# A change to a kernel

A Trainium2 kernel in raw Bass. Each change is traced through the code before it is run; then its result is given, and at the end why.

## The inputs

The reference program's inputs, by name, type and shape:

~~~text
x: float32 [4, 256, 256]
ctx_512: float32 [4, 256, 64]
g_xattn: float32 [1]
g_ffn: float32 [1]
L0_xattn_W0: float32 [8, 64, 32]
L0_xattn_a_self0: float32 [8, 32]
L0_xattn_a_neigh0: float32 [8, 32]
L0_xattn_b0: float32 [8, 32]
L0_xattn_W1: float32 [8, 256, 32]
L0_xattn_a_self1: float32 [8, 32]
L0_xattn_a_neigh1: float32 [8, 32]
L0_xattn_b1: float32 [8, 32]
L0_ffn_Wg1: float32 [8, 256]
L0_ffn_Wg2: float32 [8, 8]
L0_ffn_Wup: float32 [8, 128, 256]
L0_ffn_bup: float32 [8, 128]
L0_ffn_Wdown: float32 [8, 256, 128]
L0_ffn_bdown: float32 [8, 256]
~~~

## The kernel

This version passes the check below. Parts that the changes do not touch are left out, as marked.

~~~python
from contextlib import ExitStack
import numpy as np
import concourse.bass as bass
from concourse import mybir
ALU = mybir.AluOpType
ACT = mybir.ActivationFunctionType
AX = mybir.AxisListType
F32 = mybir.dt.float32
F32R = mybir.dt.float32r
BF16 = mybir.dt.bfloat16
I32 = mybir.dt.int32
U32 = mybir.dt.uint32
P = 128
B, N, D = 4, 256, 256
FIN = 64
H, FO = 8, 32
E, HE = 8, 128
T = B * N
NT = T // P
C = N // P
STEPS = B * E
PICK_LAG = 8
DOWN_LAG = PICK_LAG + 2
SILU_SLOTS = PICK_LAG + 1
HID_SLOTS = 3
WQ = 4
EQ = E // WQ
EPS = 1e-5
MASK = 1e10
LRELU = 0.2
PK_W0, PK_B0, PK_GATE, PK_BUP, PK_WG1, PK_WG2 = 0, 256, 258, 260, 268, 284
PK = PK_WG2 + E * E
def build(nc, x, ctx_in, ctx_t, small, w1, bias_2, b0_r, b1_r, wup, wdown, bdown_2, check_w, avec, out):
    with ExitStack() as stack:
        def sb(name, shape, dt=F32):
            return stack.enter_context(nc.sbuf_tensor(name, shape, dt))
        def sem(name):
            return stack.enter_context(nc.semaphore(name))
# ... lines 39 to 75 left out
        h1 = sb("h1", [P, B, C, N])
        h1_hi, h1_lo = sb("h1_hi", [P, B, C, N], F32R), sb("h1_lo", [P, B, C, N], F32R)
# ... lines 78 to 117 left out
        def slots(t):
            flat = t.rearrange("p b c n -> p (b c n)") if len(t.shape) == 4 else t.rearrange("p a b -> p (a b)")
            return [flat[:, k * C * N:(k + 1) * C * N].rearrange("p (c n) -> p c n", c=C) for k in range(4)]
        gz, gexp, pr, alpha_t = slots(elu_exp[:])
        sc, sc2, alpha, gh = slots(h1[:])
        feat, fprod, gh_t, spare_slot = slots(out_sb[:])
        mask, a01_bc, a23_bc, b_bc = slots(xn[:])
# ... lines 125 to 136 left out
        bank = stack.enter_context(nc.psum_tensor("bank", [P, 8, 512], F32))
        TURN, ONCE, TWICE, FEAT0, FEAT1 = (2, 0, 2, 0), 4, 5, (6, 7, 6, 7), (1, 3, 6, 7)
        XT, ROUTE, UP, PICK, DOWN = 0, 2, (4, 5), (1, 3), (6, 7)
        x_in = [sem(f"x_in{b}") for b in range(B)]
        ctx_ld, small_ld, w1_ld, bias_ld, wup_ld, wdown_ld, bdown_ld, check_ld = (
            sem(n) for n in ("ctx_ld", "small_ld", "w1_ld", "bias_ld", "wup_ld", "wdown_ld", "bdown_ld", "check_ld"))
        raw_zero, ident_bf_rdy, ident_rdy, pick_raw, pick_rdy, consts_rdy, ones_r_rdy, gates_rdy, bias_zero = (
            sem(n) for n in ("raw_zero", "ident_bf_rdy", "ident_rdy", "pick_raw", "pick_rdy", "consts_rdy", "ones_r_rdy",
                             "gates_rdy", "bias_zero"))
        ctx_hi_rdy, ctx_lo_rdy, w0_hi_rdy, w0_lo_rdy, w1_hi_rdy, w1_lo_rdy, wup_hi_rdy, wup_lo_rdy = (
            sem(n) for n in ("ctx_hi_rdy", "ctx_lo_rdy", "w0_hi_rdy", "w0_lo_rdy", "w1_hi_rdy", "w1_lo_rdy", "wup_hi_rdy",
                             "wup_lo_rdy"))
        wdown_hi_rdy, wdown_lo_rdy, bdown_hi_rdy, bdown_lo_rdy, wg1_hi_rdy, wg1_lo_rdy, bias_hi_rdy, bias_rdy = (
            sem(n) for n in ("wdown_hi_rdy", "wdown_lo_rdy", "bdown_hi_rdy", "bdown_lo_rdy", "wg1_hi_rdy", "wg1_lo_rdy",
                             "bias_hi_rdy", "bias_rdy"))
        top_rdy, onehot_rdy, turn_mm, onehot_t_rdy, once_mm, once_rdy, twice_mm, twice_rdy = (
            sem(n) for n in ("top_rdy", "onehot_rdy", "turn_mm", "onehot_t_rdy", "once_mm", "once_rdy", "twice_mm",
                             "twice_rdy"))
        feat0_mm, neg0_rdy, exp0_rdy, h1_rdy, h1_hi_rdy, h1_lo_rdy = (
            sem(n) for n in ("feat0_mm", "neg0_rdy", "exp0_rdy", "h1_rdy", "h1_hi_rdy", "h1_lo_rdy"))
        feat1_mm, neg1_rdy, exp1_rdy, elu1_rdy, xa_rdy = (
            sem(n) for n in ("feat1_mm", "neg1_rdy", "exp1_rdy", "elu1_rdy", "xa_rdy"))
        peaks_part, peaks_rdy, peaks_all_rdy, check_step, xsq_rdy, flag_step, good_rdy, flag_rdy = (
            sem(n) for n in ("peaks_part", "peaks_rdy", "peaks_all_rdy", "check_step", "xsq_rdy", "flag_step", "good_rdy",
                             "flag_rdy"))
        stat_rdy, mv_rdy, veps_rdy, rstd_rdy, xn_rdy, xt_mm, xt_hi_rdy, xt_lo_rdy = (
            sem(n) for n in ("stat_rdy", "mv_rdy", "veps_rdy", "rstd_rdy", "xn_rdy", "xt_mm", "xt_hi_rdy", "xt_lo_rdy"))
        gate_mm, gate_in_rdy, gate_h_rdy, logit_step, ldiff_rdy, lidx_rdy, lth_rdy, score_step, score_rdy, score_mm, score_t_rdy = (
            sem(n) for n in ("gate_mm", "gate_in_rdy", "gate_h_rdy", "logit_step", "ldiff_rdy", "lidx_rdy", "lth_rdy",
                             "score_step", "score_rdy", "score_mm", "score_t_rdy"))
        up_mm, pick_mm, silu_rdy, hid_rdy, hid_hi_rdy, hid_lo_rdy, down_mm, out_rdy, stored = (
            sem(n) for n in ("up_mm", "pick_mm", "silu_rdy", "hid_rdy", "hid_hi_rdy", "hid_lo_rdy", "down_mm", "out_rdy",
                             "stored"))
        g_bc_ld, g_graph_ld, g_stat, g_mv, g_vec, g_sqrt, g_feat_mm, g_feat, g_diag, g_row_mm, g_max, g_exp = (
            sem(n) for n in ("g_bc_ld", "g_graph_ld", "g_stat", "g_mv", "g_vec", "g_sqrt", "g_feat_mm", "g_feat", "g_diag",
                             "g_row_mm", "g_max", "g_exp"))
        g_alpha, g_alpha_mm, g_alpha_t, g_out_mm, g_z, g_neg, g_zexp, g_h, g_h_mm, g_h_t, g_xa = (
            sem(n) for n in ("g_alpha", "g_alpha_mm", "g_alpha_t", "g_out_mm", "g_z", "g_neg", "g_zexp", "g_h", "g_h_mm",
                             "g_h_t", "g_xa"))
        block = stack.enter_context(nc.Block())
        VEC_HEAD = 5
        VEC_LAYER = 4 + H * VEC_HEAD
        VEC_GRAPH = 6 + 2 * VEC_LAYER
        LOGIT_STEPS = 2 + C
        SCORE_STEPS = 9
        def pair(b):
            return slice(C * b, C * b + C)
        def turned_bank(b):
            return bank[:, TURN[b], 0:N].bitcast(BF16).rearrange("p (c n) -> p c n", c=C)
        def both(k):
            return bank[:, k, :].rearrange("p (c n) -> p c n", c=C)
        def quarter(q):
            return slice(q * EQ * HE, (q + 1) * EQ * HE), slice(q * EQ, (q + 1) * EQ)
        def on_general(eng, body):
            eng.wait_ge(flag_rdy, 1)
            v = eng.value_load(flag[0:1, 0:1])
            with eng.If(v != 0):
                body()
            with eng.Else():
                eng.wait_ge(flag_rdy, 1)
            eng.wait_ge(flag_rdy, 1)
        @block.sync
        def _(sp):
            def load_x(b):
                sp.dma_start(x_sb[:, pair(b), :], x[b].rearrange("(c p) d -> p c d", p=P)).then_inc(x_in[b], 16)
            load_x(0)
            load_x(1)
            sp.dma_start(small_sb[:], small).then_inc(small_ld, 16)
            sp.wait_ge(bias_zero, 1)
            sp.dma_start(bias_sb[0:33:32, :, :], bias_2).then_inc(bias_ld, 16)
            load_x(2)
            load_x(3)
            sp.dma_start(w1_sb[:], w1).then_inc(w1_ld, 16)
            sp.dma_start(wup_sb[:], wup).then_inc(wup_ld, 16)
            sp.dma_start(wdown_sb[:], wdown).then_inc(wdown_ld, 16)
            sp.dma_start(bdown_sb[:], bdown_2).then_inc(bdown_ld, 16)
            sp.dma_start(check_sb[:], check_w).then_inc(check_ld, 16)
            sp.dma_start(a_sb[:], avec.rearrange("k h o -> h k o")).then_inc(check_ld, 16)
            def store(run):
                for b in range(B):
                    sp.wait_ge(out_rdy, NT * run + C * (b + 1))
                    sp.dma_start(out[b].rearrange("(c p) d -> p c d", p=P), out_sb[:, pair(b), :]).then_inc(stored, 16)
                sp.wait_ge(stored, 16 * B * (run + 1))
            store(0)
            def general():
                sp.dma_start(b_bc[:, 0, :], b0_r.broadcast_to([P, H * FO])).then_inc(g_bc_ld, 16)
                sp.dma_start(b_bc[:, 1, :], b1_r.broadcast_to([P, H * FO])).then_inc(g_bc_ld, 16)
                for k in range(4):
                    sp.dma_start(a_bc[k][:, 0, :], avec[k].rearrange("h o -> (h o)").rearrange("(a n) -> a n", a=1)
                                 .broadcast_to([P, H * FO])).then_inc(g_bc_ld, 16)
                with sp.Fori(0, B) as b:
                    sp.wait_ge(g_xa, b + 1)
                    sp.dma_start(ctxt_b, ctx_t[:, bass.ds(b * N, N)]).then_inc(g_graph_ld, 16)
                store(1)
            on_general(sp, general)
        def row_power(pool, run, b):
            nb = run * B + b
            pool.wait_ge(mv_rdy, (nb + 1) * C)
            nc.gpsimd.tensor_scalar(veps[:, pair(b)], mv[:, pair(b), 1], EPS, None, ALU.add).then_inc(veps_rdy, 1)
            pool.wait_ge(veps_rdy, nb + 1)
            nc.gpsimd.tensor_tensor(rstd[:, pair(b)], veps[:, pair(b)], powers[:, 0:C], ALU.pow).then_inc(rstd_rdy, 1)
        def scores(pool, run, b):
            nb = run * B + b
            r = pair(b)
            done = [nb * SCORE_STEPS]
            def link(ins, chained=True):
                done[0] += 1
                ins.then_inc(score_step, 1)
                if chained:
                    pool.wait_ge(score_step, done[0])
            pool.wait_ge(lidx_rdy, C * (nb + 1))
            link(nc.gpsimd.tensor_copy(lidx_f[:, r, 0:2], lidx[:, r, 0:2]))
            pool.wait_ge(lth_rdy, nb + 1)
            link(nc.gpsimd.tensor_scalar(prob[:, 0, r], lth[:, r], 0.5, 0.5, ALU.mult, ALU.add), False)
            link(nc.gpsimd.tensor_scalar(prob[:, 1, r], lth[:, r], -0.5, 0.5, ALU.mult, ALU.add))
            for k in range(2):
                for t in range(C * b, C * b + C):
                    link(nc.gpsimd.tensor_scalar(hit[:, k, t, :], expert_no[:], lidx_f[:, t, k:k + 1], prob[:, k, t:t + 1],
                                                 ALU.is_equal, ALU.mult), k == 1 and t == C * b + C - 1)
            link(nc.gpsimd.tensor_tensor(score[:, r, :], hit[:, 0, r, :], hit[:, 1, r, :], ALU.add))
            link(nc.gpsimd.tensor_copy(score_hi[:, r, :], score[:, r, :]))
            if run >= 1:
                pool.wait_ge(score_mm, run * B)
            nc.gpsimd.tensor_copy(score_parts[:, r, 0:E], score_hi[:, r, :].bitcast(F32)).then_inc(score_rdy, 1)
            nc.gpsimd.tensor_tensor(score_parts[:, r, E:2 * E], score[:, r, :], score_hi[:, r, :].bitcast(F32),
                                    ALU.subtract).then_inc(score_rdy, 1)
            assert done[0] == (nb + 1) * SCORE_STEPS
        @block.gpsimd
        def _(pool):
            nc.gpsimd.memset(ident_bf[:], 0.0).then_inc(raw_zero, 1)
            nc.gpsimd.memset(pick_f, 0.0).then_inc(raw_zero, 1)
            nc.gpsimd.memset(ident[:], 0.0).then_inc(raw_zero, 1)
            pool.wait_ge(raw_zero, 1)
            nc.gpsimd.affine_select(out=ident_bf[:], in_=ident_bf[:], compare_op=ALU.not_equal, fill=1.0, base=0,
                                    pattern=[[-1, P]], channel_multiplier=1).then_inc(ident_bf_rdy, 1)
            pool.wait_ge(raw_zero, 3)
            nc.gpsimd.affine_select(out=ident[:], in_=ident[:], compare_op=ALU.not_equal, fill=1.0, base=0,
                                    pattern=[[-1, P]], channel_multiplier=1).then_inc(ident_rdy, 1)
            nc.gpsimd.affine_select(out=pick_f, in_=pick_f, compare_op=ALU.not_equal, fill=1.0, base=0,
                                    pattern=[[-1, E], [0, P]], channel_multiplier=1).then_inc(pick_raw, 1)
            pool.wait_ge(pick_raw, 1)
            nc.gpsimd.affine_select(out=pick_f, in_=pick_f, compare_op=ALU.not_equal, fill=1.0, base=-E,
                                    pattern=[[-1, E], [0, P]], channel_multiplier=1).then_inc(pick_raw, 1)
            nc.gpsimd.iota(expert_no[:], pattern=[[1, E]], base=0, channel_multiplier=0,
                           allow_small_or_imprecise_dtypes=True).then_inc(consts_rdy, 1)
            nc.gpsimd.memset(ones[:], 1.0).then_inc(consts_rdy, 1)
            nc.gpsimd.memset(powers[:, 0:NT], -0.5).then_inc(consts_rdy, 1)
            nc.gpsimd.memset(powers[:, NT:2 * NT], 0.5).then_inc(consts_rdy, 1)
            pool.wait_ge(consts_rdy, 4)
            for t in range(C * (B - 1), NT):
                pool.wait_ge(top_rdy, t + 1)
                nc.gpsimd.tensor_scalar(onehot[:, t, :], x_sb[:, t, :], top[:, t, 0:1], None, ALU.is_equal).then_inc(onehot_rdy, 1)
            pool.wait_ge(w1_hi_rdy, 1)
            nc.gpsimd.tensor_tensor(w1_lo[:], w1_sb[:], w1_hi[:].bitcast(F32), ALU.subtract).then_inc(w1_lo_rdy, 1)
            def wup_part(q):
                cols, _ = quarter(q)
                pool.wait_ge(wup_hi_rdy, q + 1)
                nc.gpsimd.tensor_tensor(wup_lo[:, :, cols], wup_sb[:, :, cols], wup_hi[:, :, cols].bitcast(F32),
                                        ALU.subtract).then_inc(wup_lo_rdy, 1)
            def wdown_part(q):
                _, es = quarter(q)
                pool.wait_ge(wdown_hi_rdy, q + 1)
                nc.gpsimd.tensor_tensor(wdown_lo[:, es, :], wdown_sb[:, es, :], wdown_hi[:, es, :].bitcast(F32),
                                        ALU.subtract).then_inc(wdown_lo_rdy, 1)
            wup_part(0)
            wup_part(1)
            row_power(pool, 0, 0)
            wup_part(2)
            wup_part(3)
            row_power(pool, 0, 1)
            wdown_part(0)
            scores(pool, 0, 0)
            wdown_part(1)
            row_power(pool, 0, 2)
            wdown_part(2)
            wdown_part(3)
            row_power(pool, 0, 3)
            scores(pool, 0, 1)
            done = [0]
            def link(ins):
                done[0] += 1
                ins.then_inc(check_step, 1)
                pool.wait_ge(check_step, done[0])
            def tt(o, a, b, op):
                link(nc.gpsimd.tensor_tensor(o, a, b, op))
            def ts(o, a, *rest):
                link(nc.gpsimd.tensor_scalar(o, a, *rest))
            def check_bound():
                pool.wait_ge(peaks_rdy, 1)
                nc.gpsimd.partition_all_reduce(peaks_all[:], peaks[:], P, bass.bass_isa.ReduceOp.max).then_inc(peaks_all_rdy, 1)
                pool.wait_ge(peaks_all_rdy, 1)
                cmax, c0, c1, as0, an0, as1, an1, b0max = (peaks_all[:, k:k + 1] for k in range(8))
# ... lines 329 to 339 left out
            def check_rows():
                pool.wait_ge(xsq_rdy, NT)
                ts(rms[:], xsq[:], 1.0 / D, EPS, ALU.mult, ALU.add)
                tt(rms[:], rms[:], powers[:, NT:2 * NT], ALU.pow)
                tt(lead[:], top[:, :, 0], top[:, :, 1], ALU.subtract)
                ts(size[:], top[:, :, 0], -1.0, 0.0, ALU.mult, ALU.max)
                ts(good[:], top[:, :, 0], 0.0, None, ALU.max)
# ... lines 347 to 350 left out
                tt(need[:], need[:], size[:], ALU.add)
                tt(lead[:], lead[:], need[:], ALU.subtract)
                ts(good[:], lead[:], 0.0, None, ALU.is_gt)
                nc.gpsimd.partition_all_reduce(good_all[:], good[:], P, bass.bass_isa.ReduceOp.add).then_inc(good_rdy, 1)
            check_bound()
            scores(pool, 0, 2)
            check_rows()
            scores(pool, 0, 3)
            def general():
                for b in range(B):
                    row_power(pool, 1, b)
                for b in range(B):
                    scores(pool, 1, b)
            on_general(pool, general)
        def act_xt(act, run, b):
            act.wait_ge(xt_mm, run * B + b + 1)
            nc.scalar.copy(xt_hi[:, b, :, :], both(XT)).then_inc(xt_hi_rdy, 1)
        def act_gate(act, run, b):
            act.wait_ge(gate_in_rdy, run * B + b + 1)
            nc.scalar.activation(gate_h[:, pair(b), :], gate_in[:, pair(b), :], ACT.Tanh).then_inc(gate_h_rdy, 1)
        def act_diff(act, run, b):
            act.wait_ge(ldiff_rdy, run * B + b + 1)
            nc.scalar.activation(lth[:, pair(b)], ldiff[:, pair(b)], ACT.Tanh, scale=0.5).then_inc(lth_rdy, 1)
        def act_silu(act, run, k):
            n = run * STEPS + k
            act.wait_ge(up_mm, n + 1)
            if n >= SILU_SLOTS:
                act.wait_ge(hid_rdy, n - SILU_SLOTS + 1)
            nc.scalar.activation(act_out[:, n % SILU_SLOTS, :], bank[:, UP[n % 2], 0:N], ACT.Silu,
                                 bias=bup_sb[:, k % E:k % E + 1]).then_inc(silu_rdy, 1)
        def act_hid(act, run, k):
            n = run * STEPS + k
            act.wait_ge(hid_rdy, n + 1)
            if n >= HID_SLOTS:
                act.wait_ge(down_mm, n - HID_SLOTS + 1)
            nc.scalar.copy(hid_hi[:, n % HID_SLOTS, :], hid[:, n % 2, :]).then_inc(hid_hi_rdy, 1)
        def act_experts(act, run):
            for i in range(STEPS + PICK_LAG):
                b, e = i // E, i % E
                if i < STEPS:
                    act_silu(act, run, i)
                    if b >= 1 and e == 1:
                        act_gate(act, run, b)
                    if b >= 1 and e == 2:
                        act_diff(act, run, b)
                if i >= PICK_LAG:
                    act_hid(act, run, i - PICK_LAG)
                if e == 4 and b + 1 < B:
                    act_xt(act, run, b + 1)
                if run == 0 and 12 <= i < 12 + NT:
                    t = i - 12
                    nc.scalar.activation(out_sq(t), x_sb[:, t, :], ACT.Square, accum_out=xsq[:, t:t + 1]).then_inc(xsq_rdy, 1)
        def out_sq(t):
            return h1[:, t // 2, t % 2, :]
        @block.scalar
        def _(act):
            act.dma_start(ctx_sb[:], ctx_in).then_inc(ctx_ld, 16)
            nc.scalar.preload_act_table(ACT.Exp)
            act.wait_ge(ctx_ld, 16)
            nc.scalar.copy(ctx_parts[:, :, 0:FIN], ctx_sb[:]).then_inc(ctx_hi_rdy, 1)
            def turned(b):
                act.wait_ge(turn_mm, b + 1)
                nc.scalar.copy(onehot_t[:, b, :, :], turned_bank(b)).then_inc(onehot_t_rdy, 1)
            def once_copy(b):
                act.wait_ge(once_mm, b + 1)
                nc.scalar.copy(once[:, b, :, :], bank[:, ONCE, 0:N].rearrange("p (c n) -> p c n", c=C)).then_inc(once_rdy, 1)
            def twice_copy(b):
                act.wait_ge(twice_mm, b + 1)
                nc.scalar.copy(twice[:, b, :], bank[:, TWICE, 0:N]).then_inc(twice_rdy, 1)
            def exp0(b):
                act.wait_ge(feat0_mm, b + 1)
                nc.scalar.activation(elu_exp[:, b, :, :], both(FEAT0[b]), ACT.Relu, scale=-1.0).then_inc(neg0_rdy, 1)
                act.wait_ge(neg0_rdy, b + 1)
                nc.scalar.activation(elu_exp[:, b, :, :], elu_exp[:, b, :, :], ACT.Exp, scale=-1.0).then_inc(exp0_rdy, 1)
            def h1_part(b):
                act.wait_ge(h1_rdy, b + 1)
                nc.scalar.copy(h1_hi[:, b, :, :], h1[:, b, :, :]).then_inc(h1_hi_rdy, 1)
            def exp1(b):
                act.wait_ge(feat1_mm, b + 1)
                nc.scalar.activation(elu_exp[:, b, :, :], both(FEAT1[b]), ACT.Relu, scale=-1.0).then_inc(neg1_rdy, 1)
                act.wait_ge(neg1_rdy, b + 1)
                nc.scalar.activation(elu_exp[:, b, :, :], elu_exp[:, b, :, :], ACT.Exp, scale=-1.0).then_inc(exp1_rdy, 1)
            def wup_part(q):
                cols, _ = quarter(q)
                act.wait_ge(wup_ld, 16)
                nc.scalar.copy(wup_hi[:, :, cols], wup_sb[:, :, cols]).then_inc(wup_hi_rdy, 1)
            def wdown_part(q):
                _, es = quarter(q)
                act.wait_ge(wdown_ld, 16)
                nc.scalar.copy(wdown_hi[:, es, :], wdown_sb[:, es, :]).then_inc(wdown_hi_rdy, 1)
# ... lines 441 to 445 left out
            nc.scalar.copy(bias_parts[:], bias_sb[:]).then_inc(bias_hi_rdy, 1)
            turned(1)
            twice_copy(0)
            nc.scalar.activation(gates[:], small_sb[:, PK_GATE:PK_BUP], ACT.Tanh).then_inc(gates_rdy, 1)
            turned(2)
            once_copy(1)
            act.wait_ge(w1_ld, 16)
            nc.scalar.copy(w1_hi[:], w1_sb[:]).then_inc(w1_hi_rdy, 1)
            exp0(0)
            twice_copy(1)
            once_copy(2)
            turned(3)
            wup_part(0)
            h1_part(0)
            exp0(1)
            twice_copy(2)
            once_copy(3)
            wup_part(1)
            h1_part(1)
            exp1(0)
            twice_copy(3)
            exp0(2)
            wup_part(2)
            exp1(1)
            h1_part(2)
            exp0(3)
            wup_part(3)
            wdown_part(0)
            h1_part(3)
            exp1(2)
            act_xt(act, 0, 0)
            wdown_part(1)
            exp1(3)
            act_gate(act, 0, 0)
            wdown_part(2)
            act_diff(act, 0, 0)
            wdown_part(3)
            act_experts(act, 0)
            def general():
                with act.Fori(0, B) as b:
                    act.wait_ge(g_vec, b * VEC_GRAPH + 1)
                    nc.scalar.activation(grstd[:], gve[:], ACT.Sqrt).then_inc(g_sqrt, 1)
                    for l in range(2):
                        act.wait_ge(g_feat_mm, b * 2 + (l + 1))
                        nc.scalar.copy(feat, bank[:, 0, :]).then_inc(g_feat, 1)
                        with act.Fori(0, H) as h:
                            turn = b * (2 * H) + h + (l * H + 1)
                            act.wait_ge(g_max, turn)
                            for c in range(C):
                                nc.scalar.activation(pr[:, c, :], sc2[:, c, :], ACT.Exp, bias=nmax[:, c:c + 1],
                                                     accum_out=psum_p[:, c:c + 1]).then_inc(g_exp, 1)
                            act.wait_ge(g_alpha_mm, turn)
                            nc.scalar.copy(alpha_t, bank[:, 2, :]).then_inc(g_alpha_t, 1)
                        act.wait_ge(g_z, b * 2 + (l + 1))
                        nc.scalar.activation(gneg, gz, ACT.Relu, scale=-1.0).then_inc(g_neg, 1)
                        act.wait_ge(g_neg, b * 2 + (l + 1))
                        nc.scalar.activation(gexp, gneg, ACT.Exp, scale=-1.0).then_inc(g_zexp, 1)
                        if l == 0:
                            act.wait_ge(g_h_mm, b + 1)
                            nc.scalar.copy(gh_t, bank[:, 4, :]).then_inc(g_h_t, 1)
                act_xt(act, 1, 0)
                act_gate(act, 1, 0)
                act_diff(act, 1, 0)
                act_experts(act, 1)
            on_general(act, general)
        def pe_xt(pe, run, b):
            nb = run * B + b
            if nb == 0:
                pe.wait_ge(ident_rdy, 1)
            else:
                pe.wait_ge(xt_lo_rdy, nb)
            pe.wait_ge(xn_rdy, C * (nb + 1))
            for c in range(C):
                for t in range(C):
                    mm = nc.tensor.transpose(both(XT)[:, c, t * P:(t + 1) * P], xn[:, C * b + t, c * P:(c + 1) * P], ident[:])
            mm.then_inc(xt_mm, 1)
        def pe_gate(pe, run, b):
            nb = run * B + b
            if nb == 0:
                pe.wait_ge(wg1_lo_rdy, 1)
            else:
                pe.wait_ge(score_t_rdy, nb)
            pe.wait_ge(xt_lo_rdy, nb + 1)
            for t in range(C):
                dst = bank[:, ROUTE, t * 2 * E:(t + 1) * 2 * E]
                for c in range(C):
                    nc.tensor.matmul(dst, xt_hi[:, b, c, t * P:(t + 1) * P], wg1_parts[:, c, :], start=(c == 0), stop=False)
                    mm = nc.tensor.matmul(dst, xt_lo[:, b, c, t * P:(t + 1) * P], wg1_parts[:, c, :],
                                          start=False, stop=(c == C - 1))
            mm.then_inc(gate_mm, 1)
        def pe_score(pe, run, b):
            pe.wait_ge(score_rdy, 2 * (run * B + b + 1))
            for t in range(C):
                mm = nc.tensor.transpose(bank[0:2 * E, ROUTE, t * P:(t + 1) * P], score_parts[:, C * b + t, :], ident[:])
            mm.then_inc(score_mm, 1)
        def pe_up(pe, run, k):
# ... lines 542 to 544 left out
            if n >= 2:
                pe.wait_ge(silu_rdy, n - 1)
            if n < E and n % EQ == 0:
                pe.wait_ge(wup_lo_rdy, n // EQ + 1)
            dst = bank[:, UP[n % 2], 0:N]
# ... lines 550 to 566 left out
        def pe_down(pe, run, k):
            n = run * STEPS + k
            b, e = k // E, k % E
            nb = run * B + b
            if n == 0:
                pe.wait_ge(bdown_lo_rdy, 1)
            if n < E and n % EQ == 0:
                pe.wait_ge(wdown_lo_rdy, n // EQ + 1)
            if e == 0 and nb < 2:
                pe.wait_ge(elu1_rdy, 3 + nb)
            if e == 0 and nb >= 2:
                pe.wait_ge(out_rdy, (nb - 1) * C)
            pe.wait_ge(hid_hi_rdy, n + 1)
            pe.wait_ge(hid_lo_rdy, n + 1)
            for t in range(C):
                dst = bank[:, DOWN[b % 2], t * D:(t + 1) * D]
                part = slice(t * P, (t + 1) * P)
                if e == 0:
                    nc.tensor.matmul(dst, score_t[:, b, part], bdown_hi[:], start=(t == 0), stop=False, skip_group_check=True)
                    nc.tensor.matmul(dst, score_t[:, b, part], bdown_lo[:], start=False, stop=False, skip_group_check=True)
                nc.tensor.matmul(dst, hid_hi[:, n % HID_SLOTS, part], wdown_hi[:, e, :], start=False, stop=False, skip_group_check=True)
                nc.tensor.matmul(dst, hid_hi[:, n % HID_SLOTS, part], wdown_lo[:, e, :], start=False, stop=False, skip_group_check=True)
                mm = nc.tensor.matmul(dst, hid_lo[:, n % HID_SLOTS, part], wdown_hi[:, e, :], start=False,
                                      stop=(e == E - 1), skip_group_check=True)
            mm.then_inc(down_mm, 1)
        def pe_experts(pe, run):
            for i in range(STEPS + DOWN_LAG):
                b, e = i // E, i % E
                if i < STEPS:
                    pe_up(pe, run, i)
                if PICK_LAG <= i < STEPS + PICK_LAG:
                    pe_pick(pe, run, i - PICK_LAG)
                if i >= DOWN_LAG:
                    pe_down(pe, run, i - DOWN_LAG)
                if e == 4 and b + 1 < B:
                    pe_xt(pe, run, b + 1)
                if e == 6 and b < B:
                    pe_score(pe, run, b)
                if e == 7 and b + 1 < B:
                    pe_gate(pe, run, b + 1)
        @block.tensor
        def _(pe):
            def turn(b):
                if b == 0:
                    pe.wait_ge(ident_bf_rdy, 1)
                if b >= 2:
                    pe.wait_ge(onehot_t_rdy, b - 1)
                pe.wait_ge(onehot_rdy, C * (b + 1))
                for i in range(C):
# ... lines 616 to 619 left out
            def once_part(b):
                if b == 0:
                    pe.wait_ge(ctx_lo_rdy, 1)
                else:
                    pe.wait_ge(once_rdy, b)
                pe.wait_ge(onehot_t_rdy, b + 1)
# ... lines 626 to 630 left out
            def twice_part(b):
                if b >= 1:
                    pe.wait_ge(twice_rdy, b)
                pe.wait_ge(once_rdy, b + 1)
                for j in range(C):
                    mm = nc.tensor.matmul(bank[:, TWICE, 0:N], once[:, b, j, :], onehot_t[:, b, j, :],
                                          start=(j == 0), stop=(j == C - 1))
                mm.then_inc(twice_mm, 1)
            def feat0(b):
# ... lines 640 to 643 left out
                if b >= 2:
                    pe.wait_ge(h1_rdy, b - 1)
                pe.wait_ge(twice_rdy, b + 1)
                for c in range(C):
                    dst = bank[:, FEAT0[b], c * N:(c + 1) * N]
                    nc.tensor.matmul(dst, bias_parts[:, 0, c * P:(c + 1) * P], ones_r[:], start=True, stop=False)
                    nc.tensor.matmul(dst, w0_hi[:, c * P:(c + 1) * P], twice[:, b, :], start=False, stop=False)
                    mm = nc.tensor.matmul(dst, w0_lo[:, c * P:(c + 1) * P], twice[:, b, :], start=False, stop=True)
                mm.then_inc(feat0_mm, 1)
            def feat1(b):
                if b == 0:
                    pe.wait_ge(w1_lo_rdy, 1)
                pe.wait_ge(h1_lo_rdy, b + 1)
                for t in range(C):
                    dst = bank[:, FEAT1[b], t * D:(t + 1) * D]
                    nc.tensor.matmul(dst, ones_r[:, 0:P], bias_parts[:, 1, :], start=True, stop=False)
                    for c in range(C):
                        rows = slice(t * P, (t + 1) * P)
                        nc.tensor.matmul(dst, h1_hi[:, b, c, rows], w1_hi[:, c, :], start=False, stop=False)
                        nc.tensor.matmul(dst, h1_hi[:, b, c, rows], w1_lo[:, c, :], start=False, stop=False)
                        mm = nc.tensor.matmul(dst, h1_lo[:, b, c, rows], w1_hi[:, c, :], start=False, stop=(c == C - 1))
                mm.then_inc(feat1_mm, 1)
            turn(0)
            once_part(0)
            turn(1)
# ... lines 669 to 688 left out
            def general():
                with pe.Fori(0, B) as b:
                    for l in range(2):
                        if l == 0:
                            pe.wait_ge(g_graph_ld, b * 16 + 16)
                        else:
                            pe.wait_ge(g_h_t, b + 1)
                        for j in range(C):
                            dst = bank[:, 0, j * D:(j + 1) * D]
                            if l == 0:
                                mm = nc.tensor.matmul(dst, ctxt_b[:, j * P:(j + 1) * P], w0_sb[0:FIN, :], start=True, stop=True)
                            else:
                                for c in range(C):
                                    mm = nc.tensor.matmul(dst, gh_t[:, c, j * P:(j + 1) * P], w1_sb[:, c, :],
                                                          start=(c == 0), stop=(c == C - 1))
                        mm.then_inc(g_feat_mm, 1)
                        with pe.Fori(0, H) as h:
                            turn = b * (2 * H) + h + (l * H + 1)
                            pe.wait_ge(g_diag, turn)
                            for j in range(C):
                                mm = nc.tensor.matmul(bank[:, 1, j * P:(j + 1) * P], ones[:], diag[:, j, :],
                                                      start=True, stop=True)
                            mm.then_inc(g_row_mm, 1)
                            pe.wait_ge(g_alpha, turn * 2)
                            for i in range(C):
                                for j in range(C):
                                    mm = nc.tensor.transpose(bank[:, 2, j * N + i * P:j * N + (i + 1) * P],
                                                             alpha[:, i, j * P:(j + 1) * P], ident[:])
                            mm.then_inc(g_alpha_mm, 1)
                            pe.wait_ge(g_alpha_t, turn)
                            for i in range(C):
                                for j in range(C):
                                    mm = nc.tensor.matmul(bank[:, 3, bass.ds(h * FO + i * D, FO)],
                                                          alpha_t[:, j, i * P:(i + 1) * P],
                                                          feat[:, j, bass.ds(h * FO, FO)],
                                                          start=(j == 0), stop=(j == C - 1))
                            mm.then_inc(g_out_mm, 1)
                        if l == 0:
                            pe.wait_ge(g_h, b * 2 + 1)
                            for i in range(C):
                                for c in range(C):
                                    mm = nc.tensor.transpose(bank[:, 4, c * N + i * P:c * N + (i + 1) * P],
                                                             gh[:, i, c * P:(c + 1) * P], ident[:])
                            mm.then_inc(g_h_mm, 1)
                pe_xt(pe, 1, 0)
                pe_gate(pe, 1, 0)
                pe_experts(pe, 1)
            on_general(pe, general)
        def dve_stats(dve, run, b):
            for t in range(C * b, C * b + C):
                nc.vector.bn_stats(stat[:, t, :], xa[:, t, :]).then_inc(stat_rdy, 1)
            for t in range(C * b, C * b + C):
                dve.wait_ge(stat_rdy, NT * run + t + 1)
                nc.vector.bn_aggr(mv[:, t, :], stat[:, t, :]).then_inc(mv_rdy, 1)
        def dve_norm(dve, run, b):
            dve.wait_ge(rstd_rdy, run * B + b + 1)
            for t in range(C * b, C * b + C):
                nc.vector.tensor_scalar(xn[:, t, :], xa[:, t, :], mv[:, t, 0:1], rstd[:, t:t + 1],
                                        ALU.subtract, ALU.mult).then_inc(xn_rdy, 1)
        def dve_xt(dve, run, b):
            dve.wait_ge(xt_hi_rdy, run * B + b + 1)
            nc.vector.tensor_tensor(xt_lo[:, b, :, :], both(XT), xt_hi[:, b, :, :].bitcast(F32), ALU.subtract).then_inc(xt_lo_rdy, 1)
        def dve_gate_sum(dve, run, b):
            dve.wait_ge(gate_mm, run * B + b + 1)
            nc.vector.tensor_reduce(gate_in[:, pair(b), :],
                                    bank[:, ROUTE, 0:C * 2 * E].rearrange("p (t k e) -> p t e k", t=C, k=2),
                                    AX.X, ALU.add).then_inc(gate_in_rdy, 1)
        def dve_logits(dve, run, b):
            nb = run * B + b
            r = pair(b)
            done = [nb * LOGIT_STEPS]
            def link(ins, chained=True):
                done[0] += 1
                ins.then_inc(logit_step, 1)
                if chained:
                    dve.wait_ge(logit_step, done[0])
            dve.wait_ge(gate_h_rdy, nb + 1)
            link(nc.vector.tensor_tensor(gate_prod[:],
                                         gate_h[:, r, :].rearrange("p t (a k) -> p t a k", a=1).broadcast_to([P, C, E, E]),
                                         wg2_sb.rearrange("p (a e) k -> p a e k", a=1).broadcast_to([P, C, E, E]), ALU.mult))
            link(nc.vector.tensor_reduce(logits[:, r, :], gate_prod[:], AX.X, ALU.add))
            for t in range(C * b, C * b + C):
                link(nc.vector.max(ltop[:, t, :], logits[:, t, :]), t == C * b + C - 1)
            nc.vector.tensor_tensor(ldiff[:, r], ltop[:, r, 0], ltop[:, r, 1], ALU.subtract).then_inc(ldiff_rdy, 1)
            for t in range(C * b, C * b + C):
                nc.vector.max_index(lidx[:, t, :], ltop[:, t, :], logits[:, t, :]).then_inc(lidx_rdy, 1)
            assert done[0] == (nb + 1) * LOGIT_STEPS
        def dve_scores(dve, run, b):
            dve.wait_ge(score_mm, run * B + b + 1)
            nc.vector.tensor_copy(score_t[:, b, :], bank[0:2 * E, ROUTE, 0:N]).then_inc(score_t_rdy, 1)
# ... lines 779 to 787 left out
        def dve_weigh_lo(dve, run, k):
            n = run * STEPS + k
            dve.wait_ge(hid_hi_rdy, n + 1)
            if n >= HID_SLOTS:
                dve.wait_ge(down_mm, n - HID_SLOTS + 1)
            nc.vector.tensor_tensor(hid_lo[:, n % HID_SLOTS, :], hid[:, n % 2, :], hid_hi[:, n % HID_SLOTS, :].bitcast(F32),
                                    ALU.subtract).then_inc(hid_lo_rdy, 1)
        def dve_finish(dve, run, b):
            dve.wait_ge(down_mm, (run * B + b + 1) * E)
            if run == 1 and b == 0:
                dve.wait_ge(stored, 16 * B)
            for t in range(C):
                nc.vector.scalar_tensor_tensor(out=out_sb[:, C * b + t, :], in0=bank[:, DOWN[b % 2], t * D:(t + 1) * D],
                                               scalar=gates[:, 1:2], in1=xa[:, C * b + t, :],
                                               op0=ALU.mult, op1=ALU.add).then_inc(out_rdy, 1)
        def dve_experts(dve, run, extra):
            for i in range(STEPS + PICK_LAG + 1):
                b, e = i // E, i % E
                if e == 0 and 1 <= b < B:
                    dve_gate_sum(dve, run, b)
                if PICK_LAG <= i < STEPS + PICK_LAG:
                    dve_weigh(dve, run, i - PICK_LAG)
                if i > PICK_LAG:
                    dve_weigh_lo(dve, run, i - PICK_LAG - 1)
                if e == 1 and 1 <= b < B:
                    dve_logits(dve, run, b)
                for step in extra.get(i, ()):
                    step()
                if e == 3 and b >= 2:
                    dve_finish(dve, run, b - 2)
                if e == 5 and b + 1 < B:
                    dve_xt(dve, run, b + 1)
                if e == 6 and b + 2 < B:
                    dve_norm(dve, run, b + 2)
                if e == 7 and b < B:
                    dve_scores(dve, run, b)
            dve_finish(dve, run, B - 1)
        @block.vector
        def _(dve):
            nc.vector.memset(bias_sb[:], 0.0).then_inc(bias_zero, 1)
            nc.vector.memset(ones_r[:].bitcast(F32), 1.0).then_inc(ones_r_rdy, 1)
            nc.vector.memset(peaks[:], 0.0).then_inc(peaks_part, 1)
            def rows_top(b):
                dve.wait_ge(x_in[b], 16)
                for t in range(C * b, C * b + C):
                    nc.vector.max(top[:, t, :], x_sb[:, t, :]).then_inc(top_rdy, 1)
                for t in range(C * b, C * b + C if b < B - 1 else C * b):
                    dve.wait_ge(top_rdy, t + 1)
                    nc.vector.tensor_scalar(onehot[:, t, :], x_sb[:, t, :], top[:, t, 0:1], None,
                                            ALU.is_equal).then_inc(onehot_rdy, 1)
            def elu0(b):
                dve.wait_ge(exp0_rdy, b + 1)
                nc.vector.scalar_tensor_tensor(out=h1[:, b, :, :], in0=elu_exp[:, b, :, :], scalar=-1.0,
                                               in1=both(FEAT0[b]), op0=ALU.add, op1=ALU.max).then_inc(h1_rdy, 1)
            def elu0_lo(b):
                dve.wait_ge(h1_hi_rdy, b + 1)
                nc.vector.tensor_tensor(h1_lo[:, b, :, :], h1[:, b, :, :], h1_hi[:, b, :, :].bitcast(F32),
                                        ALU.subtract).then_inc(h1_lo_rdy, 1)
            def elu1(b):
                dve.wait_ge(exp1_rdy, b + 1)
                nc.vector.scalar_tensor_tensor(out=elu_exp[:, b, :, :], in0=elu_exp[:, b, :, :], scalar=-1.0,
                                               in1=both(FEAT1[b]), op0=ALU.add, op1=ALU.max).then_inc(elu1_rdy, 1)
            def gated(b):
                dve.wait_ge(elu1_rdy, b + 1)
                if b == 0:
                    dve.wait_ge(gates_rdy, 1)
                nc.vector.scalar_tensor_tensor(out=xa[:, pair(b), :], in0=elu_exp[:, b, :, :], scalar=gates[:, 0:1],
                                               in1=x_sb[:, pair(b), :], op0=ALU.mult, op1=ALU.add).then_inc(xa_rdy, 1)
            def stats(b):
                dve.wait_ge(xa_rdy, b + 1)
                dve_stats(dve, 0, b)
            rows_top(0)
            dve.wait_ge(ctx_hi_rdy, 1)
            nc.vector.tensor_tensor(ctx_parts[:, :, FIN:2 * FIN], ctx_sb[:], ctx_parts[:, :, 0:FIN].bitcast(F32),
                                    ALU.subtract).then_inc(ctx_lo_rdy, 1)
            rows_top(1)
            dve.wait_ge(small_ld, 16)
            dve.wait_ge(w0_hi_rdy, 1)
            nc.vector.tensor_tensor(w0_lo[:], w0_sb, w0_hi[:].bitcast(F32), ALU.subtract).then_inc(w0_lo_rdy, 1)
            dve.wait_ge(bias_hi_rdy, 1)
            nc.vector.tensor_tensor(bias_parts[32:33, :, :], bias_sb[32:33, :, :], bias_parts[32:33, :, :].bitcast(F32),
                                    ALU.subtract).then_inc(bias_rdy, 1)
            rows_top(2)
            rows_top(3)
            nc.vector.tensor_copy(wg1_parts[:, :, 0:E], wg1_sb).then_inc(wg1_hi_rdy, 1)
            dve.wait_ge(wg1_hi_rdy, 1)
            nc.vector.tensor_tensor(wg1_parts[:, :, E:2 * E], wg1_sb, wg1_parts[:, :, 0:E].bitcast(F32),
                                    ALU.subtract).then_inc(wg1_lo_rdy, 1)
            dve.wait_ge(pick_raw, 2)
            nc.vector.tensor_copy(pick[:], pick_f).then_inc(pick_rdy, 1)
            elu0(0)
            elu0_lo(0)
            elu0(1)
            dve.wait_ge(bdown_ld, 16)
            nc.vector.tensor_copy(bdown_hi[:], bdown_sb[:]).then_inc(bdown_hi_rdy, 1)
            elu0_lo(1)
            dve.wait_ge(bdown_hi_rdy, 1)
            nc.vector.tensor_tensor(bdown_lo[:], bdown_sb[:], bdown_hi[:].bitcast(F32), ALU.subtract).then_inc(bdown_lo_rdy, 1)
            elu1(0)
            gated(0)
            elu0(2)
            stats(0)
            elu1(1)
            elu0_lo(2)
            dve_norm(dve, 0, 0)
            elu0(3)
            gated(1)
            elu0_lo(3)
            stats(1)
            elu1(2)
            dve_xt(dve, 0, 0)
            gated(2)
            dve_norm(dve, 0, 1)
            dve_gate_sum(dve, 0, 0)
            elu1(3)
            dve_logits(dve, 0, 0)
            def check_peaks():
                w0t = check_sb[:, 0:C * FIN].rearrange("p (c k) -> p c k", c=C)
                w1t = check_sb[:, C * FIN:].rearrange("p (c k) -> p c k", c=C)
                dve.wait_ge(check_ld, 32)
                dve.wait_ge(peaks_part, 1)
                nc.vector.tensor_reduce(peaks[:, 0:1], ctx_sb[:], AX.XY, ALU.max, apply_absolute_value=True).then_inc(peaks_part, 1)
                nc.vector.tensor_reduce(colsum[:, 0:2], w0t, AX.X, ALU.add, apply_absolute_value=True).then_inc(peaks_part, 1)
                nc.vector.tensor_reduce(colsum[:, 2:4], w1t, AX.X, ALU.add, apply_absolute_value=True).then_inc(peaks_part, 1)
                nc.vector.tensor_reduce(peaks[0:H, 3:7], a_sb[:], AX.X, ALU.add, apply_absolute_value=True).then_inc(peaks_part, 1)
                nc.vector.tensor_reduce(peaks[:, 7:8], b0_sb, AX.X, ALU.max, apply_absolute_value=True).then_inc(peaks_part, 1)
                dve.wait_ge(peaks_part, 6)
                nc.vector.tensor_reduce(peaks[:, 1:3], colsum[:].rearrange("p (k c) -> p k c", c=2), AX.X, ALU.max
                                        ).then_inc(peaks_rdy, 1)
            def check_flag():
                dve.wait_ge(good_rdy, 1)
                nc.vector.tensor_reduce(flag_f[:], good_all[:], AX.X, ALU.min).then_inc(flag_step, 1)
                dve.wait_ge(flag_step, 1)
                nc.vector.tensor_scalar(flag_f[:], flag_f[:], float(P), None, ALU.is_lt).then_inc(flag_step, 1)
                dve.wait_ge(flag_step, 2)
                nc.vector.tensor_copy(flag[:], flag_f[:]).then_inc(flag_rdy, 1)
            dve_experts(dve, 0, {0: [lambda: stats(2)], 1: [lambda: gated(3)], 2: [lambda: stats(3)], 20: [check_peaks],
                                 STEPS: [check_flag]})
            def general():
                nc.vector.memset(nmax[:], 0.0).then_inc(g_xa, 1)
                for t in range(NT):
                    nc.vector.bn_stats(xstat[:, t, :], x_sb[:, t, :]).then_inc(g_stat, 1)
                for t in range(NT):
                    dve.wait_ge(g_stat, t + 1)
                    nc.vector.bn_aggr(xmv[:, t, :], xstat[:, t, :]).then_inc(g_mv, 1)
                dve.wait_ge(g_mv, NT)
                with dve.Fori(0, B) as b:
                    def link(ins, base):
                        ins.then_inc(g_vec, 1)
                        dve.wait_ge(g_vec, base)
# ... lines 938 to 941 left out
                    for c in range(C):
                        rows = x_sb[:, bass.ds(b * C + c, 1), :].rearrange("p a n -> p (a n)")
                        link(nc.vector.tensor_scalar(mask[:, c, :], rows, xmv[:, bass.ds(b * C + c, 1), 0],
                                                     grstd[:, c:c + 1], ALU.subtract, ALU.mult), g0 + (3 + c))
                    link(nc.vector.tensor_scalar(mask, mask, -1.0, 1.0, ALU.mult, ALU.add), g0 + 5)
                    link(nc.vector.tensor_scalar(mask, mask, -MASK, None, ALU.mult), g0 + 6)
# ... lines 948 to 998 left out
_OUT = ("out", (B, N, D))
def kernel(x, ctx_512, g_xattn, g_ffn, L0_xattn_W0, L0_xattn_a_self0, L0_xattn_a_neigh0, L0_xattn_b0, L0_xattn_W1,
# ... lines 1001 to 1004 left out
    def a(v):
        return np.asarray(v)
    def by_partition(v):
        return v.reshape(-1, P, v.shape[-1]).transpose(1, 0, 2).reshape(P, -1)
# ... lines 1009 to 1038 left out
    for name, v in arrays.items():
        feed[f"in_{name}"] = np.ascontiguousarray(v)
        args.append(nc.dram_tensor(f"in_{name}", v.shape, mybir.dt.from_np(v.dtype), kind="ExternalInput").ap())
    args.append(nc.dram_tensor(_OUT[0], _OUT[1], F32, kind="ExternalOutput").ap())
# ... lines 1043 to 1050 left out
~~~

## The check

Each version is built for the chip and then run in the instruction-level simulator with its race detector on. The run must end, and the outputs must be finite and agree with the reference within bounds. A version can fail by a data race, a semaphore race, a deadlock, NaN or inf, wrong values, a read of memory that it has not written, or a refusal by the build. The simulator fills memory that was never written with NaN and refuses most reads of bytes that still belong to an earlier tile. The race detector takes semaphore waits and drains, with what follows from them, as order. Queue order serves between TensorE's matmuls and transposes, except in the row-tile case below; on another engine it does not order a compute instruction's write after an earlier compute instruction's read, whatever the distance. It also counts as data races, when nothing orders them, two engines on one PSUM bank and 32-partition quadrant, reads included; two matmuls from different row tiles of one tiling mode into one bank and quadrant; and two Pool instructions in which different Q7 cores both read or both write the same 16 partitions, the cores being counted from each operand's start partition. A wait on an engine's compute instruction covers its earlier compute instructions. Most reads of SBUF or PSUM bytes last written under another tensor's name are refused, padding included.

## Change 1, to the kernel above

~~~diff
--- before.py
+++ after.py
@@ -152,8 +152,8 @@
         top_rdy, onehot_rdy, turn_mm, onehot_t_rdy, once_mm, once_rdy, twice_mm, twice_rdy = (
             sem(n) for n in ("top_rdy", "onehot_rdy", "turn_mm", "onehot_t_rdy", "once_mm", "once_rdy", "twice_mm",
                              "twice_rdy"))
-        feat0_mm, neg0_rdy, exp0_rdy, h1_rdy, h1_hi_rdy, h1_lo_rdy = (
-            sem(n) for n in ("feat0_mm", "neg0_rdy", "exp0_rdy", "h1_rdy", "h1_hi_rdy", "h1_lo_rdy"))
+        feat0_mm, neg0_rdy, exp0_rdy, h1_rdy, h1_hi_rdy, h1_lo_rdy, h1_lo2_rdy = (
+            sem(n) for n in ("feat0_mm", "neg0_rdy", "exp0_rdy", "h1_rdy", "h1_hi_rdy", "h1_lo_rdy", "h1_lo2_rdy"))
         feat1_mm, neg1_rdy, exp1_rdy, elu1_rdy, xa_rdy = (
             sem(n) for n in ("feat1_mm", "neg1_rdy", "exp1_rdy", "elu1_rdy", "xa_rdy"))
         peaks_part, peaks_rdy, peaks_all_rdy, check_step, xsq_rdy, flag_step, good_rdy, flag_rdy = (
@@ -301,16 +301,19 @@
             wup_part(0)
             wup_part(1)
             row_power(pool, 0, 0)
+            pool.wait_ge(h1_hi_rdy, 3)
+            nc.gpsimd.tensor_tensor(h1_lo[:, 2, :, :], h1[:, 2, :, :], h1_hi[:, 2, :, :].bitcast(F32),
+                                    ALU.subtract).then_inc(h1_lo2_rdy, 1)
             wup_part(2)
+            row_power(pool, 0, 1)
             wup_part(3)
-            row_power(pool, 0, 1)
+            scores(pool, 0, 0)
+            row_power(pool, 0, 2)
             wdown_part(0)
-            scores(pool, 0, 0)
             wdown_part(1)
-            row_power(pool, 0, 2)
+            row_power(pool, 0, 3)
             wdown_part(2)
             wdown_part(3)
-            row_power(pool, 0, 3)
             scores(pool, 0, 1)
             done = [0]
             def link(ins):
@@ -384,15 +387,17 @@
             if n >= HID_SLOTS:
                 act.wait_ge(down_mm, n - HID_SLOTS + 1)
             nc.scalar.copy(hid_hi[:, n % HID_SLOTS, :], hid[:, n % 2, :]).then_inc(hid_hi_rdy, 1)
-        def act_experts(act, run):
+        def act_experts(act, run, extra):
             for i in range(STEPS + PICK_LAG):
                 b, e = i // E, i % E
                 if i < STEPS:
                     act_silu(act, run, i)
                     if b >= 1 and e == 1:
                         act_gate(act, run, b)
-                    if b >= 1 and e == 2:
+                    if e == 1 + min(b, 1):
                         act_diff(act, run, b)
+                for step in extra.get(i, ()):
+                    step()
                 if i >= PICK_LAG:
                     act_hid(act, run, i - PICK_LAG)
                 if e == 4 and b + 1 < B:
@@ -455,32 +460,28 @@
             twice_copy(1)
             once_copy(2)
             turned(3)
-            wup_part(0)
             h1_part(0)
             exp0(1)
             twice_copy(2)
             once_copy(3)
+            wup_part(0)
+            h1_part(1)
             wup_part(1)
-            h1_part(1)
             exp1(0)
             twice_copy(3)
             exp0(2)
-            wup_part(2)
             exp1(1)
             h1_part(2)
             exp0(3)
-            wup_part(3)
-            wdown_part(0)
+            wup_part(2)
             h1_part(3)
             exp1(2)
             act_xt(act, 0, 0)
-            wdown_part(1)
+            wup_part(3)
+            wdown_part(0)
             exp1(3)
             act_gate(act, 0, 0)
-            wdown_part(2)
-            act_diff(act, 0, 0)
-            wdown_part(3)
-            act_experts(act, 0)
+            act_experts(act, 0, {2: [lambda: wdown_part(1)], 4: [lambda: wdown_part(2)], 6: [lambda: wdown_part(3)]})
             def general():
                 with act.Fori(0, B) as b:
                     act.wait_ge(g_vec, b * VEC_GRAPH + 1)
@@ -505,8 +506,7 @@
                             nc.scalar.copy(gh_t, bank[:, 4, :]).then_inc(g_h_t, 1)
                 act_xt(act, 1, 0)
                 act_gate(act, 1, 0)
-                act_diff(act, 1, 0)
-                act_experts(act, 1)
+                act_experts(act, 1, {})
             on_general(act, general)
         def pe_xt(pe, run, b):
             nb = run * B + b
@@ -600,7 +600,7 @@
                     pe_down(pe, run, i - DOWN_LAG)
                 if e == 4 and b + 1 < B:
                     pe_xt(pe, run, b + 1)
-                if e == 6 and b < B:
+                if e == 5 and b < B:
                     pe_score(pe, run, b)
                 if e == 7 and b + 1 < B:
                     pe_gate(pe, run, b + 1)
@@ -653,7 +653,10 @@
             def feat1(b):
                 if b == 0:
                     pe.wait_ge(w1_lo_rdy, 1)
-                pe.wait_ge(h1_lo_rdy, b + 1)
+                if b == 2:
+                    pe.wait_ge(h1_lo2_rdy, 1)
+                else:
+                    pe.wait_ge(h1_lo_rdy, b + 1 - b // 3)
                 for t in range(C):
                     dst = bank[:, FEAT1[b], t * D:(t + 1) * D]
                     nc.tensor.matmul(dst, ones_r[:, 0:P], bias_parts[:, 1, :], start=True, stop=False)
@@ -817,10 +820,10 @@
                     dve_finish(dve, run, b - 2)
                 if e == 5 and b + 1 < B:
                     dve_xt(dve, run, b + 1)
-                if e == 6 and b + 2 < B:
+                if e == 6 and b < B:
+                    dve_scores(dve, run, b)
+                if e == 7 and b + 2 < B:
                     dve_norm(dve, run, b + 2)
-                if e == 7 and b < B:
-                    dve_scores(dve, run, b)
             dve_finish(dve, run, B - 1)
         @block.vector
         def _(dve):
@@ -864,10 +867,10 @@
             dve.wait_ge(small_ld, 16)
             dve.wait_ge(w0_hi_rdy, 1)
             nc.vector.tensor_tensor(w0_lo[:], w0_sb, w0_hi[:].bitcast(F32), ALU.subtract).then_inc(w0_lo_rdy, 1)
+            rows_top(2)
             dve.wait_ge(bias_hi_rdy, 1)
             nc.vector.tensor_tensor(bias_parts[32:33, :, :], bias_sb[32:33, :, :], bias_parts[32:33, :, :].bitcast(F32),
                                     ALU.subtract).then_inc(bias_rdy, 1)
-            rows_top(2)
             rows_top(3)
             nc.vector.tensor_copy(wg1_parts[:, :, 0:E], wg1_sb).then_inc(wg1_hi_rdy, 1)
             dve.wait_ge(wg1_hi_rdy, 1)
@@ -888,19 +891,18 @@
             elu0(2)
             stats(0)
             elu1(1)
-            elu0_lo(2)
             dve_norm(dve, 0, 0)
             elu0(3)
             gated(1)
             elu0_lo(3)
+            dve_xt(dve, 0, 0)
+            elu1(2)
             stats(1)
-            elu1(2)
-            dve_xt(dve, 0, 0)
+            dve_gate_sum(dve, 0, 0)
             gated(2)
-            dve_norm(dve, 0, 1)
-            dve_gate_sum(dve, 0, 0)
             elu1(3)
             dve_logits(dve, 0, 0)
+            dve_norm(dve, 0, 1)
             def check_peaks():
                 w0t = check_sb[:, 0:C * FIN].rearrange("p (c k) -> p c k", c=C)
                 w1t = check_sb[:, C * FIN:].rearrange("p (c k) -> p c k", c=C)
@@ -921,7 +923,7 @@
                 nc.vector.tensor_scalar(flag_f[:], flag_f[:], float(P), None, ALU.is_lt).then_inc(flag_step, 1)
                 dve.wait_ge(flag_step, 2)
                 nc.vector.tensor_copy(flag[:], flag_f[:]).then_inc(flag_rdy, 1)
-            dve_experts(dve, 0, {0: [lambda: stats(2)], 1: [lambda: gated(3)], 2: [lambda: stats(3)], 20: [check_peaks],
+            dve_experts(dve, 0, {0: [lambda: stats(2)], 1: [lambda: gated(3)], 2: [lambda: stats(3)], 11: [check_peaks],
                                  STEPS: [check_flag]})
             def general():
                 nc.vector.memset(nmax[:], 0.0).then_inc(g_xa, 1)
~~~

### Trace

1. Hunks in order.
   - New semaphore `h1_lo2_rdy`.
   - Pool: the subtraction for `h1_lo[:, 2]` is added after `row_power(0,0)`. The `wup_part`, `wdown_part`, `row_power` and `scores(0)` calls are reordered.
   - `act_experts` gets `extra`, and `act_diff(b=0)` moves to i=1.
   - ACT prologue: weight splits are reordered, and `wdown_part(1..3)` go to i=2,4,6. The run-1 call matches.
   - PE: `pe_score` moves from e=6 to e=5 (bank 2). `feat1` waits are changed (banks 1,3,6,7).
   - DVE loop: `dve_scores` moves to e=6, `dve_norm(b+2)` to e=7.
   - DVE prologue: the bias remainder moves after `rows_top(2)`, `elu0_lo(2)` is dropped, and `dve_xt(0)`, `stats(1)`, gate sum and `dve_norm(1)` are reordered.
   - `check_peaks` moves from 20 to 11.

2. Semaphore counts for `h1_lo`. The DVE now increments `h1_lo_rdy` for batches 0, 1, 3, ending at 3. `b + 1 - b // 3` gives 1, 2 and, for b=3, 3. Batch 2 waits on `h1_lo2_rdy` 1, incremented once by Pool. Each has one producer engine. The declared names total about 116 with the new one, under the 256 of the Trainium skill's overview. The counts close.

3. Is the Pool operation legal, and are its inputs ready? Operands are SBUF, [128,2,256], in the same form as the Pool `w1_lo` subtraction; no PSUM is involved. `pool.wait_ge(h1_hi_rdy, 3)` is met by `h1_part(2)`, which waited `h1_rdy` 3, incremented by `elu0(2)`. So both `h1[:,2]` and `h1_hi[:,2]` are complete. All partitions start at 0, so each Q7 core stays on its own 16. The output slice has no other printed writer in run 0.

4. Does dropping `elu0_lo(2)` leave bank 6 open? `feat1(2)` overwrites bank 6, read by `exp0(2)` on ACT and `elu0(2)` on DVE. The chain is `neg0_rdy`/`exp0_rdy` 3, then `h1_rdy` 3, `h1_hi_rdy` 3, Pool, `h1_lo2_rdy`, PE. Both readers finish first. For bank 7, `feat1(3)` waits `h1_lo_rdy` 3, posted by `elu0_lo(3)` after `h1_hi_rdy` 4, which follows `h1_rdy` 4. That is closed too.

5. Can ACT overwrite `h1[:,2]` during Pool's read? `out_sq(4)` and `out_sq(5)` write it at i=16,17. Earlier on ACT, `exp1(2)` waits `feat1_mm` 3, whose matmuls waited `h1_lo2_rdy`. Thus the Pool read precedes the write. `exp1(2)` also overwrites `elu_exp[:,2]`, which `elu0(2)` read; the same chain orders it.

6. Prologue deadlock, Pool against the others.
   - Before the new wait Pool needs `wup_hi_rdy` 2 and `mv_rdy` 2. ACT gives the splits before `exp1(0)`; DVE gives `stats(0)` after `elu0(2)`, needing `exp1(0)` and `exp0(2)`.
   - `h1_hi_rdy` 3 needs `exp1(1)` and `elu0(2)`; neither needs Pool beyond `w1_lo_rdy`, posted earlier.
   - `wup_part(2)` follows `exp0(3)` on ACT, which is independent of DVE after `elu0(2)`.
   - `row_power(1)` needs `mv_rdy` 4. DVE runs `elu0_lo(3)`, `dve_xt(0)`, `elu1(2)`, `stats(1)`. `dve_xt(0)` needs ACT past `exp1(2)`, hence `feat1(2)`, hence the Pool subtraction already issued before.

   `h1_part(3)` precedes `exp1(2)` and needs `elu0(3)`, which precedes `dve_xt(0)`. No cycle. The PE prologue order is left out; the new dependences above point only to earlier items, and either placing of `feat1(3)` against `pe_xt(0)` works, since `elu0_lo(3)` precedes `dve_xt(0)`.

7. `act_diff(0)` after two SiLUs: does `scores(0)` close a ring? `scores(0)` waits `lth_rdy` 1. ACT i=1 needs `up_mm` 2. `pe_up(0)` needs `wup_lo_rdy` 1; `pe_up(1)` adds no quarter. Neither printed wait needs scores; further lines of `pe_up` are left out. Pool has finished all four `wup` parts before `scores(0)`. The condition `e == 1 + min(b, 1)` fires at i=1, 10, 18, 26: once per batch.

8. First expert trips.
   - PE i=4: `pe_xt(1)` needs `xn_rdy` 4, from `dve_norm(1)`, which needs `rstd_rdy` 2; `row_power(1)` is before `scores(0)` on Pool.
   - PE i=5: `pe_score(0)` waits `score_rdy` 2. Scores need logits from the DVE prologue and the ACT i=1 tanh.
   - DVE i=5: `dve_xt(1)` needs ACT i=4 and PE i=4. DVE i=6: `score_mm` 1. DVE i=7: `rstd_rdy` 3, from `row_power(2)` needing `stats(2)` at DVE i=0.
   - PE i=7: `pe_gate(1)` needs `score_t_rdy` 1 and `xt_lo_rdy` 2, both from DVE i≤6.

   All progress.

9. Weight splits against the down product. ACT gives `wdown_hi_rdy` 2, 3, 4 at i=2,4,6. SiLU 6 needs `pe_up(6)` with `wup_lo_rdy` 4, available. Pool places `wdown_part(0)` after `scores(0)` and `row_power(2)`. `pe_down(0)` at PE i=10 waits 1, and steps 2, 4, 6 at i=12,14,16 wait 2, 3, 4. `row_power(3)` needs `stats(3)` at DVE i=2. No dependence runs back to PE i=10.

10. Middle trip, batch 1. Gate sum is at DVE i=8, gate tanh at ACT i=9, logits at DVE i=9, `act_diff(1)` at ACT i=10. `act_hid(1)` comes after that gate tanh and needs weigh 1, which DVE issues before logits. `pe_score(1)` at i=13 waits `score_rdy` 4; Pool has by then only the weight splits and `row_power(3)` in front. DVE i=15 takes `rstd_rdy` 4, before `pe_xt(3)` at PE i=20.

11. Last trips. `scores(2)` follows `check_bound`, fed by DVE i=11; `pe_score(2)` is at i=21. `scores(3)` follows `check_rows`, needing `xsq_rdy` 8 from ACT i=19; `pe_score(3)` is at i=29, DVE reads at i=30. Part of `check_bound` and `check_rows` is left out. `check_peaks` reads loads guarded by `check_ld` 32, and its `peaks_part` wait of 6 counts one memset and five reductions.

12. Bank 2 with the earlier score transpose. `gate_sum(b)` reads it; `gate_in_rdy`, `gate_h_rdy`, `lidx_rdy` and `score_rdy` then order `pe_score(b)`. `pe_gate(b+1)` waits `score_t_rdy`. No two engines meet.

13. Same-engine reads on DVE. The Trainium skill warns that the DRAIN after every Vector op does not make such reads safe. `dve_norm(1)` reads `mv` and `rstd` after `rstd_rdy` 2, which follows `mv_rdy` 4; `stats(1)` waited `xa_rdy` 2. `stats(2)` and `stats(3)` wait `xa_rdy` 3 and 4, covering their norms. `bias_parts` still follows `bias_hi_rdy`, and `rows_top(2)` needs only `x_in[2]`.

14. Run 1. `act_diff(1,0)` at i=1 needs `up_mm` 34, after `pe_gate(1,0)`. Pool waits in `scores(1,0)` for `lth_rdy` 5, ACT's fifth. The DVE start of run 1 is left out; the printed parts form no cycle.

15. Weighing. No fault is established. The riskiest new access is Pool's read of `h1[:,2]` with its write of `h1_lo[:,2]`, closed by `pool.wait_ge(h1_hi_rdy, 3)` before it and `pe.wait_ge(h1_lo2_rdy, 1)` after it. Residual doubt lies in the left-out PE prologue and run-1 code. The forecast is a pass.

Verdict before the run: it passes the check (chance of passing: 88 in 100).

### Result

The version passed the check.

## Why change 1 passed

A near version failed with a semaphore race:

~~~text
SemaphoreRace: DVE (I-2670) increments semaphore 150:h1_lo_rdy from 3 to 4 and is not ordered after PE (I-1130)'s wait for it >= 3, which can be met by Pool (I-153) (incremented it to 3) and also by this update: on hardware the wait may pass after either.
~~~

From that version to this one:

~~~diff
--- before.py
+++ after.py
@@ -153,6 +153,6 @@
             sem(n) for n in ("top_rdy", "onehot_rdy", "turn_mm", "onehot_t_rdy", "once_mm", "once_rdy", "twice_mm",
                              "twice_rdy"))
-        feat0_mm, neg0_rdy, exp0_rdy, h1_rdy, h1_hi_rdy, h1_lo_rdy = (
-            sem(n) for n in ("feat0_mm", "neg0_rdy", "exp0_rdy", "h1_rdy", "h1_hi_rdy", "h1_lo_rdy"))
+        feat0_mm, neg0_rdy, exp0_rdy, h1_rdy, h1_hi_rdy, h1_lo_rdy, h1_lo2_rdy = (
+            sem(n) for n in ("feat0_mm", "neg0_rdy", "exp0_rdy", "h1_rdy", "h1_hi_rdy", "h1_lo_rdy", "h1_lo2_rdy"))
         feat1_mm, neg1_rdy, exp1_rdy, elu1_rdy, xa_rdy = (
             sem(n) for n in ("feat1_mm", "neg1_rdy", "exp1_rdy", "elu1_rdy", "xa_rdy"))
@@ -304,5 +304,5 @@
             pool.wait_ge(h1_hi_rdy, 3)
             nc.gpsimd.tensor_tensor(h1_lo[:, 2, :, :], h1[:, 2, :, :], h1_hi[:, 2, :, :].bitcast(F32),
-                                    ALU.subtract).then_inc(h1_lo_rdy, 1)
+                                    ALU.subtract).then_inc(h1_lo2_rdy, 1)
             wup_part(2)
             row_power(pool, 0, 1)
@@ -654,5 +654,8 @@
                 if b == 0:
                     pe.wait_ge(w1_lo_rdy, 1)
-                pe.wait_ge(h1_lo_rdy, b + 1)
+                if b == 2:
+                    pe.wait_ge(h1_lo2_rdy, 1)
+                else:
+                    pe.wait_ge(h1_lo_rdy, b + 1 - b // 3)
                 for t in range(C):
                     dst = bank[:, FEAT1[b], t * D:(t + 1) * D]
~~~

The change moves the batch 2 remainder, `h1_lo[:, 2]`, from DVE to Pool, while DVE still makes batches 0, 1 and 3. The easiest place to break is the count that `feat1` waits on. In the near version Pool and DVE both incremented `h1_lo_rdy`, and PE waited `h1_lo_rdy, b + 1`. The message names PE's wait for >= 3, Pool (I-153), which took the semaphore to 3, and DVE (I-2670), which took it from 3 to 4. DVE's fourth increment by value comes from `elu0_lo(3)`, likely I-2670. It waits only on `h1_hi_rdy` 4, which ACT posts without any regard to Pool's subtraction or PE's wait. So DVE's update could be the one that makes 3, and `feat1(2)` could start before Pool's write had landed.

In this version `h1_lo_rdy` and `h1_lo2_rdy` have one producing engine each. `pe.wait_ge(h1_lo2_rdy, 1)` can be met only by Pool's single increment. `b + 1 - b // 3` asks DVE's semaphore for 1, 2 and 3 at b = 0, 1, 3, and DVE makes exactly three increments. The rule, that a wait must not be one that unordered increments can meet alternately, comes from the message. The hazard follows from the code's counts and the engines being unsynchronized; no chip run shows it.

The trace in hindsight. The forecast was right. Step 2 decided it: "Each has one producer engine", with waits 1, 2, 3 and a separate 1; steps 3 to 5 close the data side.

Step 2's total also holds: the printed declarations give 4 `x_in`, 8 loads and 103 others before the change, 115, so 116 with `h1_lo2_rdy`, under 256.

Steps 6, 7, 11 and 14 rested partly on left-out lines (PE prologue, `pe_up`, the two checks, run 1). The pass settles the doubts about deadlock and race in the simulated run; whether run 1's branch was executed is not shown.

To carry over. When one item of a counted series moves to another engine, check that every wait on the shared semaphore can be met by only one set of increments; a separate semaphore for the moved item needs the waits for the later items renumbered.
